# The last units of a fused cross-attention kernel: transposed scores alternate between two PSUM buffers, and the last batch's output projections move into freed score banks and the freed x buffer

A Trainium2 kernel in raw Bass, reviewed for correctness before it was run.

## The reference

~~~python
import numpy as np
import jax
import jax.numpy as jnp
def _softmax(x, axis=-1):
    return jax.nn.softmax(x, axis=axis)
def _gelu(x):
    return jax.nn.gelu(x, approximate=True)
def _silu(x):
    return jax.nn.silu(x)
def _sigmoid(x):
    return jax.nn.sigmoid(x)
def _layernorm(x, axis=-1, eps=1e-05):
    m = jnp.mean(x, axis=axis, keepdims=True)
    v = jnp.var(x, axis=axis, keepdims=True)
    return (x - m) / jnp.sqrt(v + eps)
def _scatter_add(tgt, idx, src, axis=0):
    return tgt.at[idx].add(src)
def _segment_sum(src, seg, n):
    return jax.ops.segment_sum(src, seg, n)
kernel_name = 'mk_xattn_seq_d1_seqx_r2_fa052a'
def setup_inputs(seed: int=0):
    np.random.seed(seed)
    _w = jnp.asarray
    def _rec_inputs():
        import jax
        import jax.numpy as jnp
        _rk = jax.random.key(seed)
        x = -0.0001233 + 1 * jax.random.normal(jax.random.fold_in(_rk, 1), (16, 512, 640), jnp.float32)
        _lenS = 512 - jax.random.randint(jax.random.fold_in(_rk, 7), (16,), 0, max(1, 512 // 4) + 1, jnp.int32)
        _lenS2 = 512 - jax.random.randint(jax.random.fold_in(_rk, 8), (16,), 0, max(1, 512 // 4) + 1, jnp.int32)
        _ctx_2048P = jax.random.normal(jax.random.fold_in(_rk, 11), (16, 16, 1024), jnp.float32)
        _ctx_2048c = jax.random.dirichlet(jax.random.fold_in(_rk, 511), 0.3 * jnp.ones((16,), jnp.float32), (16, 512))
        _ctx_2048t = jnp.einsum('bsk,bkd->bsd', _ctx_2048c, _ctx_2048P)
        _ctx_2048t = _ctx_2048t * jax.lax.rsqrt(jnp.mean(jnp.square(_ctx_2048t)) + 1e-12) * 0.953939
        ctx_2048 = 0.00266749 + 0.998873 * (_ctx_2048t + 0.3 * jax.random.normal(jax.random.fold_in(_rk, 611), (16, 512, 1024), jnp.float32))
        return (x, ctx_2048)
    x, ctx_2048 = _rec_inputs()
    def _L0_xattn_setup():
        import jax, jax.numpy as jnp
        import numpy as np
        B, S, C = (2, 2048, 640)
        CA = 1024
        HEADS = 20
        HD = C // HEADS
        N_TXT, N_OBJ, N_OTH, N_IP = (77, 4, 4, 16)
        SCALE_OBJ = SCALE_OTH = SCALE_IP = 1.0
        RESCALE = 1.0
        def _heads(x):
            b, l, _ = x.shape
            return x.reshape(b, l, HEADS, HD).transpose(0, 2, 1, 3)
        def _merge(x):
            b, h, l, d = x.shape
            return x.transpose(0, 2, 1, 3).reshape(b, l, h * d)
        def _sdpa(q, k, v):
            scale = 1.0 / np.sqrt(HD).astype(np.float32)
            s = jnp.einsum('bhqd,bhkd->bhqk', q, k) * scale
            p = jax.nn.softmax(s, axis=-1)
            return jnp.einsum('bhqk,bhkd->bhqd', p, v)
        key = jax.random.key(seed)
        ks = jax.random.split(key, 16)
        g = lambda k, shp, fan: jax.random.normal(k, shp, jnp.float32) / np.sqrt(fan).astype(np.float32)
        return {'hidden_states': jax.random.normal(ks[0], (B, S, C), jnp.float32), 'encoder_hidden_states': jax.random.normal(ks[1], (B, N_TXT + N_OBJ + N_OTH + N_IP, CA), jnp.float32), 'to_q_w': g(ks[2], (C, C), C), 'to_k_w': g(ks[3], (CA, C), CA), 'to_v_w': g(ks[4], (CA, C), CA), 'to_k_object_w': g(ks[5], (CA, C), CA), 'to_v_object_w': g(ks[6], (CA, C), CA), 'to_k_others_w': g(ks[7], (CA, C), CA), 'to_v_others_w': g(ks[8], (CA, C), CA), 'to_k_ip_w': g(ks[9], (CA, C), CA), 'to_v_ip_w': g(ks[10], (CA, C), CA), 'to_out_w': g(ks[11], (C, C), C), 'to_out_b': jnp.zeros((C,), jnp.float32)}
    _L0_xattn_all = _L0_xattn_setup()
    _L0_xattn_in = {k: v for k, v in _L0_xattn_all.items() if k in ('to_q_w', 'to_k_w', 'to_v_w', 'to_k_object_w', 'to_v_object_w', 'to_k_others_w', 'to_v_others_w', 'to_k_ip_w', 'to_v_ip_w', 'to_out_w', 'to_out_b')}
    del _L0_xattn_all
    return {'x': x, 'ctx_2048': ctx_2048, 'L0_xattn_to_q_w': _L0_xattn_in['to_q_w'], 'L0_xattn_to_k_w': _L0_xattn_in['to_k_w'], 'L0_xattn_to_v_w': _L0_xattn_in['to_v_w'], 'L0_xattn_to_k_object_w': _L0_xattn_in['to_k_object_w'], 'L0_xattn_to_v_object_w': _L0_xattn_in['to_v_object_w'], 'L0_xattn_to_k_others_w': _L0_xattn_in['to_k_others_w'], 'L0_xattn_to_v_others_w': _L0_xattn_in['to_v_others_w'], 'L0_xattn_to_k_ip_w': _L0_xattn_in['to_k_ip_w'], 'L0_xattn_to_v_ip_w': _L0_xattn_in['to_v_ip_w'], 'L0_xattn_to_out_w': _L0_xattn_in['to_out_w'], 'L0_xattn_to_out_b': _L0_xattn_in['to_out_b']}
def reference(x, ctx_2048, L0_xattn_to_q_w, L0_xattn_to_k_w, L0_xattn_to_v_w, L0_xattn_to_k_object_w, L0_xattn_to_v_object_w, L0_xattn_to_k_others_w, L0_xattn_to_v_others_w, L0_xattn_to_k_ip_w, L0_xattn_to_v_ip_w, L0_xattn_to_out_w, L0_xattn_to_out_b):
    import jax
    import jax.numpy as jnp
    def _L0_xattn_ref(hidden_states, encoder_hidden_states, to_q_w, to_k_w, to_v_w, to_k_object_w, to_v_object_w, to_k_others_w, to_v_others_w, to_k_ip_w, to_v_ip_w, to_out_w, to_out_b):
        import jax, jax.numpy as jnp
        import numpy as np
        B, S, C = (2, 2048, 640)
        CA = 1024
        HEADS = 20
        HD = C // HEADS
        N_TXT, N_OBJ, N_OTH, N_IP = (77, 4, 4, 16)
        SCALE_OBJ = SCALE_OTH = SCALE_IP = 1.0
        RESCALE = 1.0
        def _heads(x):
            b, l, _ = x.shape
            return x.reshape(b, l, HEADS, HD).transpose(0, 2, 1, 3)
        def _merge(x):
            b, h, l, d = x.shape
            return x.transpose(0, 2, 1, 3).reshape(b, l, h * d)
        def _sdpa(q, k, v):
            scale = 1.0 / np.sqrt(HD).astype(np.float32)
            s = jnp.einsum('bhqd,bhkd->bhqk', q, k) * scale
            p = jax.nn.softmax(s, axis=-1)
            return jnp.einsum('bhqk,bhkd->bhqd', p, v)
        residual = hidden_states
        end = N_TXT
        ehs_txt = encoder_hidden_states[:, :end]
        ehs_obj = encoder_hidden_states[:, end:end + N_OBJ]
        ehs_oth = encoder_hidden_states[:, end + N_OBJ:end + N_OBJ + N_OTH]
        ehs_ip = encoder_hidden_states[:, end + N_OBJ + N_OTH:]
        q = _heads(hidden_states @ to_q_w)
        h_txt = _sdpa(q, _heads(ehs_txt @ to_k_w), _heads(ehs_txt @ to_v_w))
        h_obj = _sdpa(q, _heads(ehs_obj @ to_k_object_w), _heads(ehs_obj @ to_v_object_w))
        h_oth = _sdpa(q, _heads(ehs_oth @ to_k_others_w), _heads(ehs_oth @ to_v_others_w))
        h_ip = _sdpa(q, _heads(ehs_ip @ to_k_ip_w), _heads(ehs_ip @ to_v_ip_w))
        out = _merge(h_txt) + SCALE_OBJ * _merge(h_obj) + SCALE_OTH * _merge(h_oth) + SCALE_IP * _merge(h_ip)
        out = out @ to_out_w + to_out_b
        out = (out + residual) / RESCALE
        return out
    x = _L0_xattn_ref(x, ctx_2048, L0_xattn_to_q_w, L0_xattn_to_k_w, L0_xattn_to_v_w, L0_xattn_to_k_object_w, L0_xattn_to_v_object_w, L0_xattn_to_k_others_w, L0_xattn_to_v_others_w, L0_xattn_to_k_ip_w, L0_xattn_to_v_ip_w, L0_xattn_to_out_w, L0_xattn_to_out_b)
    return x
_drawn_inputs = setup_inputs
def setup_inputs(seed=0):
    import zlib
    import numpy as np
    out = dict(_drawn_inputs(seed))
    spreads = {'L0_xattn_to_out_b': (0.0, 0.1)}
    factors = {}
    for name, (base, spread) in spreads.items():
        noise = np.random.default_rng([zlib.crc32(name.encode()), seed]).standard_normal(out[name].shape)
        drawn = base * np.exp(spread * noise) if base else spread * noise
        out[name] = jnp.asarray(drawn.astype(out[name].dtype))
    for name, factor in factors.items():
        out[name] = (out[name] * factor).astype(out[name].dtype)
    return out
~~~

## The kernel before

This version passed the check below.

Parts that the change does not touch are left out, as marked.

~~~python
import math
from collections import namedtuple
from contextlib import ExitStack
import concourse.bass as bass
from concourse import mybir
ALU = mybir.AluOpType
ACT = mybir.ActivationFunctionType
AX_X = mybir.AxisListType.X
F32 = mybir.dt.float32
F32R = mybir.dt.float32r
BATCH = 16
TOK = 512
CH = 640
CTX = 1024
HD = 32
P = 128
QC = CH // P
CC = CTX // P
HPU = P // HD
N_TXT, N_OBJ, N_OTH = 77, 4, 4
SMALL = N_TXT + N_OBJ + N_OTH
REST = P - SMALL
GROUPS = 4
SCALE = float(HD) ** -0.5
HI, LO = 0, 1
PASSES = ((HI, HI), (HI, LO), (LO, HI))
IPN = TOK - SMALL + 1
REST_B = 8
RUN_LIST = ([("txt", 0), ("txt", 1), ("txt", 2), ("txt", 3), ("ip", 0), ("ip", 1), ("rest", 0), ("ip", 2), ("ip", 3),
             ("rest", 1)] + [("ip", b) for b in range(4, BATCH)])
RUNS = len(RUN_LIST)
TXT_BATCHES = ((0, 5), (5, 10), (10, 13), (13, 16))
TXT_ROWS = ((0, 384), (384, 768), (768, 1024), (1024, 1232))
LAST_TXT = 3
S_AFTER = {1: 0, 2: 1, 4: 2, 5: 3}
S_COLS = CH // 2
N_SM = BATCH * N_OBJ
SM = N_OBJ + N_OTH
KR = 5
K_COLS = SM + IPN
def v_tiles(n):
    return [(a, min(P, n - a)) for a in range(0, n, P)]
UNITS = BATCH * QC
QKR = 4
VR = 3
OR = 2
HR = 9
PR = 6
STEPS = 8
QT = TOK // P
KT = TOK // P
PAIRS = HPU * QT // 2
ITEMS = HPU * KT
DUOS = ITEMS // 2
ROWS_S = 3 * HD
TURN = 2 * GROUPS * HPU
ROWS_ST = ROWS_S + 2 * GROUPS
BLOCKS = ((HI, HI), (LO, HI), (HI, LO))
IP = GROUPS - 1
PARTS = ((0, HPU // 2), (HPU // 2, HPU))
PAIRS_UPTO = [2 * to for _, to in PARTS]
PRODUCTS = QC * len(PASSES)
Q_AHEAD = {5: (4, 8), 7: (11, 13)}
Q_BEHIND = {4: (0, 4), 5: (8, 11), 7: (13, 15)}
X_STEPS = {0: (0,), 1: (1,), 2: (2,), 3: (3,), 4: (4,)}
X_EARLY = 3
Y_LAG = 9
Y_AHEAD = {1: (0, 5), 3: (10, 15)}
Y_BEHIND = {1: (5, 10)}
FIRST = 4
Attention = namedtuple("Attention", "sync_ops pool_ops pe_ops act_ops dve_ops wq wq_raw xs x_raw s_ps st_ps om_ps "
                                    "from_run_before from_values_weights from_values")
SyncOps = namedtuple("SyncOps", "load_rows pack_queries first_keys first_values rest")
PoolOps = namedtuple("PoolOps", "less_max rest")
PeOps = namedtuple("PeOps", "queries scores rest")
ActOps = namedtuple("ActOps", "rows rest")
DveOps = namedtuple("DveOps", "set_rows keep_queries rows rest")
def attention(nc, d):
    def sem(name):
        return nc.alloc_semaphore(name)
    def at(name, shape, dt, offset):
        return nc.alloc_sbuf_tensor_at(name, shape, dt, offset=offset)
    def size(shape):
        return 4 * math.prod(shape[1:])
    def below(name, shape, dt):
        nonlocal top
        top -= size(shape)
        return at(name, shape, dt, top)
    def above(name, shape, dt):
        nonlocal low
        low += size(shape)
        return at(name, shape, dt, low - size(shape))
    pack, values_shape = [P, HPU, TOK], [P, KT, P]
    top, low = nc.sbuf_usable_end // P * P, -(-nc.sbuf_base // P) * P
    x_raw = at("xs_raw", [P, QC, TOK], F32, top - QC * TOK * 4)
    xs = below("xs", [P, 2, QC, TOK], F32R)
    wq_raw = at("wq_raw", [P, QC, CH], F32, top - QC * CH * 4)
    wq = below("wq", [P, 2, QC, CH], F32R)
    negmax = below("negmax", [P, VR, GROUPS, HPU, QT], F32)
# ... lines 100 to 121 left out
    s_ps = nc.alloc_psum_tensor("s_ps", [P, 2, 2, 512], F32)
    st_ps = nc.alloc_psum_tensor("st_ps", [P, 2, 512], F32)
    om_ps = nc.alloc_psum_tensor("om_ps", [P, 2, 512], F32)
    o_ps, m_ps = om_ps[:, 0, :], om_ps[:, 1, :]
    const_in = sem("const_in")
    wo_in = [sem(f"wo_in{c}") for c in range(QC)]
# ... lines 128 to 131 left out
    rows_in, rows_set = sem("rows_in"), sem("rows_set")
    q_acc, q_hi, q_lo = sem("q_acc"), sem("q_hi"), sem("q_lo")
    q_packed = [sem(f"q_packed{r}") for r in range(QKR)]
    k_packed = [sem(f"k_packed{r}") for r in range(QKR)]
    v_in = [sem(f"v_in{r}") for r in range(VR)]
    s_done = sem("s_done")
    s_max = sem("s_max")
    s_exp = sem("s_exp")
    row_max = sem("row_max")
    sm_sub = sem("sm_sub")
    sm_exp = sem("sm_exp")
    sm_sum = sem("sm_sum")
    ln_done = sem("ln_done")
    lse_step = sem("lse_step")
    lse_turned = sem("lse_turned")
    lse_packed = [sem(f"lse_packed{r}") for r in range(QKR)]
    st_done = sem("st_done")
    p_done = sem("p_done")
    pv_done = sem("pv_done")
    o_hi, o_lo = sem("o_hi"), sem("o_lo")
    y_done = sem("y_done")
    y_added = sem("y_added")
    res_in = [sem(f"res_in{r}") for r in range(OR)]
    y_out = [sem(f"y_out{r}") for r in range(OR)]
    def unit(u):
        return 0 <= u < UNITS
    def use(u, ring):
        return u // ring + 1
    def pair_at(m, k):
        return (m - 1, k - 6) if k >= 6 else (m - 2, k + 2)
    def duo_at(m, k):
        return (m - 3, k - 6) if k >= 6 else (m - 4, k + 2)
    def small_groups(h):
        s = small[:, QT * PARTS[h][0]:QT * PARTS[h][1], :]
        return s[:, :, 0:N_TXT], s[:, :, N_TXT:SMALL].rearrange("p w (g n) -> p w g n", g=2)
    def small_stats(tile, u, h):
        s = tile[:, u % VR, :, PARTS[h][0]:PARTS[h][1], :].rearrange("p g j t -> p (j t) g")
        return s[:, :, 0], s[:, :, 1:IP]
    def over_keys(stats, n):
        dims = len(stats.shape)
        return stats.unsqueeze(dims).to_broadcast([*stats.shape, n])
    small_rows = small[ROWS_S:ROWS_ST, :, :].rearrange("p w n -> p (w n)")[:, 0:TOK]
    def sync_ops(sp):
        def block_rows(u):
            return u // QC, slice(u % QC * P, (u % QC + 1) * P)
        def load_x(m, chunks):
            for c in chunks:
                if c < QC - 1:
                    sp.wait_ge(x_read, (m // QC - 1) * (QC - 1) + c + 1)
                else:
                    sp.wait_ge(q_acc, m)
                sp.dma_start(x_raw[:, c, :], d["xT"][m // QC, c * P:(c + 1) * P, :]).then_inc(x_in[c], 16)
        def pack_keys(u):
            r, (b, cols) = u % QKR, block_rows(u)
            if u >= QKR:
                sp.wait_ge(st_done, DUOS * (u - QKR + 1))
            for n, (_, part) in enumerate(BLOCKS):
                sp.dma_start(kpack[r][n * HD:(n + 1) * HD, :, :].bitcast(F32),
                             d["kT"][b, part, cols, :].rearrange("(j c) t -> c j t", c=HD)).then_inc(k_packed[r], 16)
        def pack_queries(u):
            r = u % QKR
            if u >= QKR:
                sp.wait_ge(st_done, DUOS * (u - QKR + 1))
            sp.wait_ge(q_lo, u + 1)
            for n, (part, _) in enumerate(BLOCKS):
                sp.dma_start(qpack[r][n * HD:(n + 1) * HD, :, :].bitcast(F32), q_out[:, part, :].bitcast(F32)).then_inc(q_packed[r], 16)
        def pack_lse(u):
            sp.wait_ge(lse_turned, u + 1)
            for b in range(QT):
                rows = qpack[u % QKR][ROWS_S:ROWS_ST, :, :].bitcast(F32).rearrange("c j (t b i) -> c j t b i", t=QT, b=QT)
                sp.dma_start(rows[:, :, :, b, :], lse_t[b * TURN:(b + 1) * TURN, :].bitcast(F32)
                             .rearrange("c (t i) -> c t i", t=QT)).then_inc(lse_packed[u % QKR], 16)
        def load_values(u):
            r, (b, cols) = u % VR, block_rows(u)
            if u >= VR:
                sp.wait_ge(pv_done, KT * (u - VR + 1))
            row = 0
            for g, n in (("txt", N_TXT), ("obj", N_OBJ), ("oth", N_OTH), ("rest", REST)):
                sp.dma_start(vt[r][row:row + n, 0, :], d[f"v_{g}_rows"][b * n:(b + 1) * n, cols]).then_inc(v_in[r], 16)
                row += n
            sp.dma_start(vt[r][:, 1:KT, :], d["v_ip_rows"][b, :, cols].rearrange("(t p) n -> p t n", p=P))\
                .then_inc(v_in[r], 16)
        def load_residual(w):
            b, rows = block_rows(w)
            if w >= OR:
                sp.wait_ge(y_out[w % OR], 16 * (use(w, OR) - 1))
            sp.dma_start(out[:, w % OR, :], d["xT"][b, rows, :]).then_inc(res_in[w % OR], 16)
        def store_output(w):
            b, rows = block_rows(w)
            sp.wait_ge(y_added, w + 1)
            sp.dma_start(d["yT"][b, rows, :], out[:, w % OR, :]).then_inc(y_out[w % OR], 16)
        def first_keys():
            pack_keys(0)
            pack_keys(1)
            pack_queries(2)
            pack_keys(2)
        def first_values():
            load_values(0)
            load_values(1)
            pack_queries(3)
            pack_lse(0)
        def load_rows():
            sp.dma_start(small_rows, d["group_rows"]).then_inc(rows_in, 16)
        def slot(m):
            if unit(m - Y_LAG):
                load_residual(m - Y_LAG)
            if unit(m - 1) and m > FIRST:
                pack_queries(m - 1)
            if unit(m - 3):
                pack_lse(m - 3)
            if unit(m - 2):
                load_values(m - 2)
            if unit(m - Y_LAG):
                store_output(m - Y_LAG)
            if (m + 1) % QC == 0 and unit(m + 1):
                load_x(m + 1, range(X_EARLY))
            if unit(m):
                pack_keys(m)
            if (m + 1) % QC == 0 and unit(m + 1):
                load_x(m + 1, range(X_EARLY, QC))
        def rest():
            pack_keys(FIRST - 1)
            sp.dma_start(bias[:, :], d["bias"]).then_inc(const_in, 16)
            for c in range(QC):
                sp.dma_start(wo_raw[:, c, :], d["wo"][c * P:(c + 1) * P, :]).then_inc(wo_in[c], 16)
            for m in range(FIRST, UNITS + Y_LAG):
                slot(m)
            for r in range(OR):
                sp.wait_ge(y_out[r], 16 * len(range(r, UNITS, OR)))
        return SyncOps(load_rows, pack_queries, first_keys, first_values, rest)
    def pool_ops(pool):
        def split_wo(c):
            pool.wait_ge(wo_in[c], 16)
            nc.gpsimd.tensor_copy(wo[:, HI, c, :], wo_raw[:, c, :]).then_inc(w_hi, 1)
            pool.wait_ge(w_hi, c + 1)
            nc.gpsimd.tensor_tensor(wo[:, LO, c, :], wo_raw[:, c, :], wo[:, HI, c, :].bitcast(F32),
                                    ALU.subtract).then_inc(w_lo, 1)
        def split_x(m, c):
            pool.wait_ge(x_in[c], 16 * (m // QC))
            nc.gpsimd.tensor_copy(xs[:, HI, c, :], x_raw[:, c, :]).then_inc(x_hi, 1)
            pool.wait_ge(x_hi, m - QC + c + 1)
            nc.gpsimd.tensor_tensor(xs[:, LO, c, :], x_raw[:, c, :], xs[:, HI, c, :].bitcast(F32),
                                    ALU.subtract).then_inc(x_lo, 1)
        def less_max(u, h):
            txt, two = small_groups(h)
            m_txt, m_two = small_stats(negmax, u, h)
            pool.wait_ge(row_max, 4 * u + 2 * (h + 1))
            nc.gpsimd.tensor_tensor(txt, txt, over_keys(m_txt, N_TXT), ALU.add).then_inc(sm_sub, 1)
            nc.gpsimd.tensor_tensor(two, two, over_keys(m_two, N_OBJ), ALU.add).then_inc(sm_sub, 1)
        def slot(m):
            for k in range(STEPS):
                if k in (3, 6) and unit(m - 2):
                    less_max(m - 2, k // 6)
                if m % QC == 0 and unit(m):
                    for c in X_STEPS.get(k, ()):
                        split_x(m, c)
                if m == FIRST + 2 and k < QC:
                    split_wo(k)
        def rest():
            nc.gpsimd.tensor_copy(kpack[FIRST - 1][ROWS_S:ROWS_ST, :, :],
                                  kpack[0][ROWS_S:ROWS_ST, :, :].bitcast(F32)).then_inc(rows_set, 1)
            pool.wait_ge(rows_set, QKR)
            for m in range(FIRST, UNITS + Y_LAG):
                slot(m)
        return PoolOps(less_max, rest)
    def pe_ops(pe):
        def scores(u, p):
            j, t0, n, r = p // 2, 2 * (p % 2), PAIRS * u + p, u % QKR
            if p == 0:
                pe.wait_ge(q_packed[r], 16 * len(BLOCKS) * use(u, QKR))
                pe.wait_ge(k_packed[r], 16 * len(BLOCKS) * use(u, QKR))
            if n >= 2:
                pe.wait_ge(s_exp, n - 1)
            for z in range(2):
                t = t0 + z
                last = nc.tensor.matmul(s_ps[:, n % 2, z, :], qpack[r][0:ROWS_S, j, t * P:(t + 1) * P],
                                        kpack[r][0:ROWS_S, j, :], start=True, stop=True)
            last.then_inc(s_done, 1)
        def scores_t(u, duo):
            r, n = u % QKR, DUOS * u + duo
            if duo == 0:
                pe.wait_ge(lse_packed[r], 16 * QT * use(u, QKR))
                if u == FIRST - 1:
                    pe.wait_ge(rows_set, QKR)
            if n > 0:
                pe.wait_ge(p_done, n)
            for z in range(2):
                kt, j = (2 * duo + z) // HPU, (2 * duo + z) % HPU
                last = nc.tensor.matmul(st_ps[:, z, :], kpack[r][0:ROWS_ST, j, kt * P:(kt + 1) * P],
                                        qpack[r][0:ROWS_ST, j, :], start=True, stop=True)
            last.then_inc(st_done, 1)
        def values(u, kt):
            r = u % VR
            if kt == 0:
                pe.wait_ge(v_in[r], 16 * 5 * use(u, VR))
                if u > 0:
                    pe.wait_ge(o_lo, u)
            pe.wait_ge(p_done, DUOS * u + HPU // 2 * (kt + 1))
            for j in range(HPU):
                last = nc.tensor.matmul(o_ps[j * HD:(j + 1) * HD, :], vt[r][:, kt, j * HD:(j + 1) * HD],
                                        probs[:, (ITEMS * u + HPU * kt + j) % PR, :], start=(kt == 0), stop=(kt == KT - 1))
            last.then_inc(pv_done, 1)
        def queries(u, products):
            if products[0] == 0:
                if unit(u - Y_LAG):
                    pe.wait_ge(y_added, u - Y_LAG + 1)
                elif u > 0:
                    pe.wait_ge(q_lo, u)
            cols = slice(u % QC * P, (u % QC + 1) * P)
            for n in products:
                c, (pw, px) = n // len(PASSES), PASSES[n % len(PASSES)]
                if u > 0 and u % QC == 0 and n % len(PASSES) == 0:
                    pe.wait_ge(x_lo, u - QC + c + 1)
                last = nc.tensor.matmul(m_ps[:, :], wq[:, pw, c, cols], xs[:, px, c, :], start=(n == 0),
                                        stop=(n == PRODUCTS - 1))
                if u % QC == QC - 1 and n % len(PASSES) == len(PASSES) - 1 and c < QC - 1:
                    last.then_inc(x_read, 1)
            if products[-1] == PRODUCTS - 1:
                last.then_inc(q_acc, 1)
        def output(w, products):
            if products[0] == 0:
                if w == 0:
                    pe.wait_ge(w_lo, QC)
                pe.wait_ge(o_lo, w // QC * QC + QC)
                if unit(w + Y_LAG - 1):
                    pe.wait_ge(q_lo, w + Y_LAG)
                elif w > 0:
                    pe.wait_ge(y_added, w)
            cols = slice(w % QC * P, (w % QC + 1) * P)
            for n in products:
                z, (pw, po) = n // len(PASSES), PASSES[n % len(PASSES)]
                last = nc.tensor.matmul(m_ps[:, :], wo[:, pw, z, cols], heads[:, (w // QC * QC + z) % HR, po, :],
                                        start=(n == 0), stop=(n == PRODUCTS - 1))
            if products[-1] == PRODUCTS - 1:
                last.then_inc(y_done, 1)
        def products_at(m, k, q_at, y_at):
            if k in q_at and unit(m):
                queries(m, range(*q_at[k]))
            if k in y_at and unit(m - Y_LAG):
                output(m - Y_LAG, range(*y_at[k]))
        def slot(m):
            for k in range(STEPS):
                u, duo = duo_at(m, k)
                if unit(u):
                    scores_t(u, duo)
                if k in (0, 2, 4) and unit(m - 4):
                    values(m - 4, k // 2)
                products_at(m, k, Q_AHEAD, Y_AHEAD)
                u, p = pair_at(m, k + 1) if k + 1 < STEPS else pair_at(m + 1, 0)
                if unit(u):
                    scores(u, p)
                products_at(m, k, Q_BEHIND, Y_BEHIND)
                if k == 6 and unit(m - 4):
                    values(m - 4, k // 2)
        def rest():
            scores_t(0, 0)
            scores_t(0, 1)
            scores(FIRST - 2, 2)
            for m in range(FIRST, UNITS + Y_LAG):
                slot(m)
        return PeOps(queries, scores, rest)
    def act_ops(act):
        def prob(u, duo):
            x = 2 * duo
            act.wait_ge(st_done, DUOS * u + duo + 1)
            kt_done = KT * u + (x + 1 - PR) // HPU + 1
            if kt_done > 0:
                act.wait_ge(pv_done, kt_done)
            at = (ITEMS * u + x) % PR
            nc.scalar.activation(probs[:, at:at + 2, :], st_ps[:, :, :], ACT.Exp).then_inc(p_done, 1)
        def ip_sums(u, p):
            j, t0, n, r = p // 2, 2 * (p % 2), PAIRS * u + p, u % VR
            act.wait_ge(s_max, 2 * (n + 1))
            for z in range(2):
                t = t0 + z
                last = nc.scalar.activation(s_ps[:, n % 2, z, SMALL:TOK], s_ps[:, n % 2, z, SMALL:TOK], ACT.Exp,
                                            bias=negmax[:, r, IP, j, t:t + 1],
                                            accum_out=sums[:, r, IP, j, t:t + 1])
            last.then_inc(s_exp, 1)
        def small_exp(u, h):
            act.wait_ge(sm_sub, 4 * u + 2 * (h + 1))
            part = small[:, QT * PARTS[h][0]:QT * PARTS[h][1], :]
            nc.scalar.activation(part, part, ACT.Exp).then_inc(sm_exp, 1)
        def logs_of(u):
            act.wait_ge(sm_sum, 4 * u + 4)
            act.wait_ge(s_exp, PAIRS * (u + 1))
            if u > 0:
                act.wait_ge(lse_step, 3 * u)
            nc.scalar.activation(logs[:, :, :, :], sums[:, u % VR, :, :, :], ACT.Ln).then_inc(ln_done, 1)
        def slot(m):
            for k in range(STEPS):
                u, duo = duo_at(m, k)
                if unit(u):
                    prob(u, duo)
                rows(m, k)
        def rows(m, k):
# ... lines 428 to 442 left out
    def dve_ops(dve):
        def set_rows():
            dve.wait_ge(rows_in, 16)
            for r in range(QKR - 1):
                nc.vector.tensor_copy(kpack[r][ROWS_S:ROWS_ST, :, :],
                                      small_rows.unsqueeze(1).to_broadcast([2 * GROUPS, HPU, TOK])).then_inc(rows_set, 1)
        def pair_max(u, p):
            j, t0, n, r = p // 2, 2 * (p % 2), PAIRS * u + p, u % VR
            dve.wait_ge(s_done, n + 1)
            nc.vector.tensor_reduce(negmax[:, r, IP, j, t0:t0 + 2], s_ps[:, n % 2, :, SMALL:TOK], AX_X, ALU.max,
                                    negate=True).then_inc(s_max, 1)
            for h, (first, _) in enumerate(PARTS):
                if p == 2 * first and u > 0:
                    dve.wait_ge(sm_sum, 4 * (u - 1) + 2 + 2 * h)
            if n == 0:
                dve.wait_ge(rows_set, QKR - 1)
            w = j * QT + t0
            nc.vector.tensor_copy(small[:, w:w + 2, :], s_ps[:, n % 2, :, 0:SMALL]).then_inc(s_max, 1)
        def small_max(u, h):
            txt, two = small_groups(h)
            m_txt, m_two = small_stats(negmax, u, h)
            dve.wait_ge(s_max, 2 * PAIRS * u + 2 * PAIRS_UPTO[h])
            nc.vector.tensor_reduce(m_txt, txt, AX_X, ALU.max, negate=True).then_inc(row_max, 1)
            nc.vector.tensor_reduce(m_two, two, AX_X, ALU.max, negate=True).then_inc(row_max, 1)
        def small_sums(u, h):
            txt, two = small_groups(h)
            s_txt, s_two = small_stats(sums, u, h)
            dve.wait_ge(sm_exp, 2 * u + h + 1)
            nc.vector.tensor_reduce(s_txt, txt, AX_X, ALU.add).then_inc(sm_sum, 1)
            nc.vector.tensor_reduce(s_two, two, AX_X, ALU.add).then_inc(sm_sum, 1)
        def neg_lse(u):
            hi, lo = (neglse2[:, :, part, :, :].rearrange("p t g j -> p g j t") for part in (HI, LO))
            dve.wait_ge(ln_done, u + 1)
            nc.vector.tensor_tensor(neglse[:, :, :, :], negmax[:, u % VR, :, :, :], logs[:, :, :, :],
                                    ALU.subtract).then_inc(lse_step, 1)
            dve.wait_ge(lse_step, 3 * u + 1)
            nc.vector.tensor_copy(hi, neglse[:, :, :, :]).then_inc(lse_step, 1)
            dve.wait_ge(lse_step, 3 * u + 2)
            nc.vector.tensor_tensor(lo, neglse[:, :, :, :], hi.bitcast(F32), ALU.subtract).then_inc(lse_step, 1)
        def turn_lse(u):
            dve.wait_ge(lse_step, 3 * u + 3)
            if u > 0:
                dve.wait_ge(lse_packed[(u - 1) % QKR], 16 * QT * use(u - 1, QKR))
            nc.vector.transpose(lse_t[:, :].bitcast(F32).rearrange("c (t i) -> c t i", t=QT), neglse2[:, :, :, :, :].bitcast(F32).rearrange("p t a g j -> p t (a g j)")).then_inc(lse_turned, 1)
        def keep_queries(u):
            dve.wait_ge(q_acc, u + 1)
            if u > 0:
                dve.wait_ge(q_packed[(u - 1) % QKR], 16 * len(BLOCKS) * use(u - 1, QKR))
            nc.vector.tensor_scalar(q_out[:, HI, :], m_ps[:, :], SCALE, None, ALU.mult).then_inc(q_hi, 1)
            dve.wait_ge(q_hi, u + 1)
            nc.vector.scalar_tensor_tensor(out=q_out[:, LO, :], in0=m_ps[:, :], scalar=SCALE,
                                           in1=q_out[:, HI, :].bitcast(F32), op0=ALU.mult,
                                           op1=ALU.subtract).then_inc(q_lo, 1)
        def heads_hi(u):
            dve.wait_ge(pv_done, KT * (u + 1))
            if u >= HR:
                dve.wait_ge(y_done, (u - HR) // QC * QC + QC)
            nc.vector.tensor_copy(heads[:, u % HR, HI, :], o_ps[:, :]).then_inc(o_hi, 1)
        def heads_lo(u):
            dve.wait_ge(o_hi, u + 1)
            nc.vector.tensor_tensor(heads[:, u % HR, LO, :], o_ps[:, :], heads[:, u % HR, HI, :].bitcast(F32),
                                    ALU.subtract).then_inc(o_lo, 1)
        def add_output(w):
            dve.wait_ge(y_done, w + 1)
            dve.wait_ge(res_in[w % OR], 16 * use(w, OR))
            nc.vector.scalar_tensor_tensor(out=out[:, w % OR, :], in0=m_ps[:, :],
                                           scalar=bias[:, w % QC:w % QC + 1], in1=out[:, w % OR, :],
                                           op0=ALU.add, op1=ALU.add).then_inc(y_added, 1)
        def slot(m):
            for k in range(STEPS):
                if k == 0 and unit(m - 5):
                    heads_hi(m - 5)
                    heads_lo(m - 5)
                row_work(m, k)
                if k == 3 and unit(m - Y_LAG):
                    add_output(m - Y_LAG)
                if k == 4 and unit(m - 2):
                    small_sums(m - 2, 0)
        def row_work(m, k):
            u, p = pair_at(m, k)
            if unit(u):
                pair_max(u, p)
            if k == 0 and unit(m - 1) and m > FIRST:
                keep_queries(m - 1)
            if k == 1 and unit(m - 3):
                small_sums(m - 3, 1)
            if k == 2 and unit(m - 3):
                neg_lse(m - 3)
                turn_lse(m - 3)
            if k in (2, 5) and unit(m - 2):
                small_max(m - 2, k // 5)
        def rows(m, k):
            row_work(m, k)
            if k == 4 and unit(m - 2):
                small_sums(m - 2, 0)
        def rest():
            dve.wait_ge(const_in, 16)
            for m in range(FIRST, UNITS + Y_LAG):
                slot(m)
        return DveOps(set_rows, keep_queries, rows, rest)
    return Attention(sync_ops, pool_ops, pe_ops, act_ops, dve_ops, wq, wq_raw, xs, x_raw, s_ps, st_ps, om_ps,
                     from_run_before, from_values_weights, from_values)
def project_context(nc, d):
    att = d["attention"] = attention(nc, d)
    wq, wq_raw, xs, x_raw = att.wq, att.wq_raw, att.xs, att.x_raw
    v_ps, k_ps, t_ps = att.s_ps, att.st_ps, att.om_ps
    with ExitStack() as ctx:
        def sb(name, shape, dt):
            return ctx.enter_context(nc.sbuf_tensor(name, shape, dt))
        def sem(name):
            return ctx.enter_context(nc.semaphore(name))
# ... lines 554 to 593 left out
        W = {"k_txt": (0, 16), "v_ip": (0, 32), "v_txt": (1, 16), "v_sm0": (1, 48), "v_sm1": (1, 80),
# ... lines 595 to 628 left out
        ORDER = []
# ... lines 630 to 639 left out
        SPLITS = {}
# ... lines 641 to 662 left out
        NUMBER = {piece: n for n, piece in enumerate(piece for step in ORDER for piece in SPLITS.get(step, ()))}
        def split_upto(*lots):
            return 1 + max(NUMBER[(kind, which, CC - 1)] for kind, which in lots)
        FIRST_S = {(m, q): n for n, (m, q) in enumerate([(1, 5), (1, 7), (2, 1), (2, 3), (2, 5), (2, 7), (3, 1), (3, 3), (3, 5), (3, 7)])}
        FIRST_Q = tuple(range(len(FIRST_S), len(FIRST_S) + 3))
        FIRST_S.update({(QC - 1, 2 * z + 1): FIRST_Q[-1] + 1 + z for z in range(4)})
        FIRST_LAST = FIRST_Q[-1] + 5
        FIRST_EXP = {("k", RUNS - 1, 1): (0, 3), ("k", RUNS - 1, 2): (3, 7), ("k", RUNS - 1, 3): (7, 14),
                     ("k", RUNS - 1, 4): (14, 18)}
        FIRST_MAX = {("k", RUNS - 1, 0): (0, 1), ("k", RUNS - 1, 1): (1, 5), ("k", RUNS - 1, 2): (5, 9),
                     ("k", RUNS - 1, 3): (9, 16), ("k", RUNS - 1, 4): (16, 18)}
        FIRST_LESS = {2: ((0, 0), (0, 1)), 3: ((1, 0),), 4: ((1, 1),)}
# ... lines 675 to 689 left out
        def _(sp):
# ... lines 691 to 752 left out
            for n in range(QC):
                sp.dma_start(wq_raw[:, n, :], d["wq"][n * P:(n + 1) * P, :]).then_inc(wq_in[n], 16)
                sp.dma_start(x_raw[:, n, :], d["xT"][0, n * P:(n + 1) * P, :]).then_inc(x_in[n], 16)
            for n in range(CC):
                load_c(RUNS - 1, n)
# ... lines 758 to 763 left out
            for r in range(KR):
                sp.wait_ge(k_stored[r], 32 * len(range(r, k_base[RUN_LIST.index(("ip", 0)) + 1], KR)))
            first.first_keys()
            for r in range(2):
                sp.wait_ge(v_stored[r], 16 * len(range(r, v_base[RUNS], 2)))
            first.first_values()
        @block.scalar
        def _(act):
            def split_hi(kind, which, n):
# ... lines 773 to 775 left out
                elif kind == "x":
                    act.wait_ge(x_in[n], 16)
                    nc.scalar.activation(xs[:, HI, n, :], x_raw[:, n, :], ACT.Copy).then_inc(piece_hi, 1)
                elif kind == "w":
                    slot, landed = W[which]
# ... lines 781 to 786 left out
            def keep_k(run, m):
                k0, (to, at, n) = k_base[run] + m, k_cols(run)
                act.wait_ge(k_acc, k0 + 1)
                if k0 >= KR:
                    act.wait_ge(k_stored[k0 % KR], 32 * (k0 // KR))
                nc.scalar.activation(k_out[:, k0 % KR, HI, to:to + n], k_place(run, m)[:, at:at + n], ACT.Copy).then_inc(k_hi, 1)
            def store_k(run, m):
                k0, (g, at), rows = k_base[run] + m, RUN_LIST[run], slice(m * P, (m + 1) * P)
# ... lines 795 to 866 left out
            for r in range(KR):
                act.wait_ge(k_stored[r], 32 * len(range(r, k_base[RUNS], KR)))
            for r in range(2):
                act.wait_ge(v_stored[r], 16 * len(range(r, v_base[RUNS], 2)))
            act.wait_ge(sv_stored, 32)
        @block.vector
        def _(dve):
            def split_lo(kind, which, n):
                dve.wait_ge(piece_hi, NUMBER[(kind, which, n)] + 1)
                if kind == "q":
                    hi, lo, raw = wq[:, HI, n, :], wq[:, LO, n, :], wq_raw[:, n, :]
# ... lines 878 to 882 left out
                else:
                    b, wd = which % 2, width(which)
                    hi, lo, raw = c[b][:, HI, n, 0:wd], c[b][:, LO, n, 0:wd], c_raw[b][:, LO, n, 0:wd]
                nc.vector.tensor_tensor(lo, raw, hi.bitcast(F32), ALU.subtract).then_inc(piece_lo, 1)
            def keep_k(run, m):
                k0, (to, at, n) = k_base[run] + m, k_cols(run)
                dve.wait_ge(k_hi, k0 + 1)
                nc.vector.tensor_tensor(k_out[:, k0 % KR, LO, to:to + n], k_place(run, m)[:, at:at + n],
                                        k_out[:, k0 % KR, HI, to:to + n].bitcast(F32), ALU.subtract).then_inc(k_lo, 1)
            def keep_t():
                dve.wait_ge(ks_hi, 2)
                nc.vector.tensor_tensor(k_small[:, LO, 0:4, :].rearrange("p m t -> p (m t)"), t_ps[:, 0, :],
                                        k_small[:, HI, 0:4, :].rearrange("p m t -> p (m t)").bitcast(F32),
# ... lines 896 to 899 left out
            for step in ORDER:
                for piece in SPLITS.get(step, ()):
                    split_lo(*piece)
                if step == ("k", RUNS - 1, 0):
                    for u in range(FIRST - 1):
                        first.keep_queries(u)
                    dve.wait_ge(v_acc, v_base[RUNS])
                    first.set_rows()
                if step[0] == "k":
# ... lines 909 to 932 left out
        def _(pe):
            def k_first():
                for q in range(CC):
                    pe.wait_ge(piece_lo, NUMBER[("c", 0, q)] + 1)
                    for m in range(QC):
# ... lines 938 to 941 left out
                        if q == CC - 1:
                            last.then_inc(k_acc, 1)
            first = att.pe_ops(pe)
            def first_scores(n):
# ... lines 946 to 948 left out
            def k_block(run, m):
                k0, n, name = k_base[run] + m, k_width(run), weight_of("k", run)
                a = 0 if group_of(run) == "ip" else k_from(run) - k_from(run) % 2
                if m == 0:
                    pe.wait_ge(piece_lo, split_upto(("c", run), ("w", name)))
                pe.wait_ge(k_lo, k0 - 1 if k0 >= QC + 2 else 2)
                for q in range(CC):
                    for z, (pw, px) in enumerate(PASSES):
# ... lines 957 to 959 left out
                    if q == CC - 1:
                        last.then_inc(k_acc, 1)
                    if run == RUNS - 1 and (m, q) in FIRST_S:
                        first_scores(FIRST_S[(m, q)])
            def v_tile(run, t):
# ... lines 965 to 971 left out
                for half in range(2):
                    for q in range(CC):
                        for z, (px, pw) in enumerate(PASSES):
                            last = nc.tensor.matmul(v_ps[0:rows, v0 % 2, half, 0:CH // 2], c[run % 2][:, px, q, a:a + rows],
                                                    w[W[name][0]][:, pw, q, half * (CH // 2):(half + 1) * (CH // 2)],
                                                    start=(q == 0 and z == 0), stop=(q == CC - 1 and z == len(PASSES) - 1))
                last.then_inc(v_acc, 1)
            def small(n):
                slot, landed = W[("k_sm0", "k_sm1", "v_sm0", "v_sm1")[n]]
# ... lines 981 to 985 left out
                for q in range(CC):
                    pe.wait_ge(w_in[slot][q], landed)
                    for g in range(2):
                        last = nc.tensor.matmul(t_ps[g * N_SM:(g + 1) * N_SM, n % 2, 0:S_COLS],
                                                c_small[:, q, g * N_SM:(g + 1) * N_SM],
                                                w_raw[slot][:, LO, q, g * S_COLS:(g + 1) * S_COLS],
                                                start=(q == 0), stop=(q == CC - 1))
                last.then_inc(s_acc, 1)
            def small_transposes():
                pe.wait_ge(eye_in, 16)
                pe.wait_ge(s_sb, 2)
                for m in range(QC):
                    last = nc.tensor.transpose(t_ps[:, m // 4, m % 4 * P:(m % 4 + 1) * P], s_rows[:, m * P:(m + 1) * P], eye[:, :])
                last.then_inc(t_done, 1)
            for kind, a, b in ORDER:
                if kind == "k" and a == 0:
# ... lines 1002 to 1021 left out
def attend(nc, d):
    att = d["attention"]
    with ExitStack() as ctx:
# ... lines 1025 to 1037 left out
        @block.vector
        def _(dve):
            att.dve_ops(dve).rest()
WEIGHTS = {"k_txt": "to_k_w", "v_txt": "to_v_w", "k_obj": "to_k_object_w", "v_obj": "to_v_object_w",
# ... lines 1042 to 1046 left out
def kernel(**inputs):
# ... lines 1048 to 1070 left out
    for name, a in host.items():
        arrays[f"in_{name}"] = _np.ascontiguousarray(a)
        d[name] = nc.dram_tensor(f"in_{name}", a.shape, F32, kind="ExternalInput").ap()
    d["kT"] = nc.dram_tensor("kT", (BATCH, 2, CH, TOK), F32, kind="Internal").ap()
    for g, n in (("txt", N_TXT), ("obj", N_OBJ), ("oth", N_OTH), ("rest", REST)):
        d[f"v_{g}_rows"] = nc.dram_tensor(f"v_{g}_rows", (BATCH * n, CH), F32, kind="Internal").ap()
    d["v_ip_rows"] = nc.dram_tensor("v_ip_rows", (BATCH, TOK - P, CH), F32, kind="Internal").ap()
    d["yT"] = nc.dram_tensor("out_yT", (BATCH, CH, TOK), F32, kind="ExternalOutput").ap()
# ... lines 1079 to 1082 left out
~~~

## The change

The change shortens the tail of the attention pipeline, where queries and plain scores have run out and PSUM banks stand idle. For the last two units the transposed scores alternate between `st_ps` and the first half of `s_ps`, so the tensor engine can work one duo ahead of the exponentials. The last batch's five output projections get a PSUM bank each and accumulate four of their five chunks before the last heads exist. Their residuals are loaded into `x_raw`, free after the last query projection, so they need no turns in the two-slot `out` ring.

~~~diff
--- before.py
+++ after.py
@@ -67,8 +67,11 @@
 Y_LAG = 9
 Y_AHEAD = {1: (0, 5), 3: (10, 15)}
 Y_BEHIND = {1: (5, 10)}
 FIRST = 4
+LAST = UNITS - QC
+LATE = UNITS - 2
+Y_LATE = {k: (2 * k, min(2 * k + 2, PRODUCTS)) for k in range(STEPS)}
 Attention = namedtuple("Attention", "sync_ops pool_ops pe_ops act_ops dve_ops wq wq_raw xs x_raw s_ps st_ps om_ps "
                                     "from_run_before from_values_weights from_values")
 SyncOps = namedtuple("SyncOps", "load_rows pack_queries first_keys first_values rest")
 PoolOps = namedtuple("PoolOps", "less_max rest")
@@ -151,8 +154,10 @@
     o_hi, o_lo = sem("o_hi"), sem("o_lo")
     y_done = sem("y_done")
     y_added = sem("y_added")
     res_in = [sem(f"res_in{r}") for r in range(OR)]
+    res_last = [sem(f"res_last{c}") for c in range(QC)]
+    y_last = sem("y_last")
     y_out = [sem(f"y_out{r}") for r in range(OR)]
     def unit(u):
         return 0 <= u < UNITS
     def use(u, ring):
@@ -160,8 +165,14 @@
     def pair_at(m, k):
         return (m - 1, k - 6) if k >= 6 else (m - 2, k + 2)
     def duo_at(m, k):
         return (m - 3, k - 6) if k >= 6 else (m - 4, k + 2)
+    def transposed(u, duo):
+        return s_ps[:, 0, :, :] if u >= LATE and duo % 2 else st_ps[:, :, :]
+    def product_bank(w):
+        return m_ps if w in (LAST - 1, UNITS - 1) or w < LAST else s_ps[:, 1 - (w - LAST) // 2, (w - LAST) % 2, :]
+    def output_rows(w):
+        return out[:, w % OR, :] if w < LAST else x_raw[:, w - LAST, :]
     def small_groups(h):
         s = small[:, QT * PARTS[h][0]:QT * PARTS[h][1], :]
         return s[:, :, 0:N_TXT], s[:, :, N_TXT:SMALL].rearrange("p w (g n) -> p w g n", g=2)
     def small_stats(tile, u, h):
@@ -218,9 +229,14 @@
             sp.dma_start(out[:, w % OR, :], d["xT"][b, rows, :]).then_inc(res_in[w % OR], 16)
         def store_output(w):
             b, rows = block_rows(w)
             sp.wait_ge(y_added, w + 1)
-            sp.dma_start(d["yT"][b, rows, :], out[:, w % OR, :]).then_inc(y_out[w % OR], 16)
+            sp.dma_start(d["yT"][b, rows, :], output_rows(w)).then_inc(y_out[w % OR] if w < LAST else y_last, 16)
+        def load_last_residuals():
+            sp.wait_ge(q_acc, UNITS)
+            for w in range(LAST, UNITS):
+                b, rows = block_rows(w)
+                sp.dma_start(output_rows(w), d["xT"][b, rows, :]).then_inc(res_last[w - LAST], 16)
         def first_keys():
             pack_keys(0)
             pack_keys(1)
             pack_queries(2)
@@ -232,10 +248,12 @@
             pack_lse(0)
         def load_rows():
             sp.dma_start(small_rows, d["group_rows"]).then_inc(rows_in, 16)
         def slot(m):
-            if unit(m - Y_LAG):
+            if unit(m - Y_LAG) and m - Y_LAG < LAST:
                 load_residual(m - Y_LAG)
+            if m == UNITS:
+                load_last_residuals()
             if unit(m - 1) and m > FIRST:
                 pack_queries(m - 1)
             if unit(m - 3):
                 pack_lse(m - 3)
@@ -256,9 +274,10 @@
                 sp.dma_start(wo_raw[:, c, :], d["wo"][c * P:(c + 1) * P, :]).then_inc(wo_in[c], 16)
             for m in range(FIRST, UNITS + Y_LAG):
                 slot(m)
             for r in range(OR):
-                sp.wait_ge(y_out[r], 16 * len(range(r, UNITS, OR)))
+                sp.wait_ge(y_out[r], 16 * len(range(r, LAST, OR)))
+            sp.wait_ge(y_last, 16 * QC)
         return SyncOps(load_rows, pack_queries, first_keys, first_values, rest)
     def pool_ops(pool):
         def split_wo(c):
             pool.wait_ge(wo_in[c], 16)
@@ -312,13 +331,17 @@
             if duo == 0:
                 pe.wait_ge(lse_packed[r], 16 * QT * use(u, QKR))
                 if u == FIRST - 1:
                     pe.wait_ge(rows_set, QKR)
-            if n > 0:
+            if u >= LATE and duo > 0:
+                pe.wait_ge(p_done, n - 1)
+            elif n > 0:
                 pe.wait_ge(p_done, n)
+            if u == LATE and duo == 1:
+                pe.wait_ge(s_exp, PAIRS * UNITS)
             for z in range(2):
                 kt, j = (2 * duo + z) // HPU, (2 * duo + z) % HPU
-                last = nc.tensor.matmul(st_ps[:, z, :], kpack[r][0:ROWS_ST, j, kt * P:(kt + 1) * P],
+                last = nc.tensor.matmul(transposed(u, duo)[:, z, :], kpack[r][0:ROWS_ST, j, kt * P:(kt + 1) * P],
                                         qpack[r][0:ROWS_ST, j, :], start=True, stop=True)
             last.then_inc(st_done, 1)
         def values(u, kt):
             r = u % VR
@@ -363,8 +386,24 @@
                 last = nc.tensor.matmul(m_ps[:, :], wo[:, pw, z, cols], heads[:, (w // QC * QC + z) % HR, po, :],
                                         start=(n == 0), stop=(n == PRODUCTS - 1))
             if products[-1] == PRODUCTS - 1:
                 last.then_inc(y_done, 1)
+        def output_upto_last(w):
+            pe.wait_ge(o_lo, UNITS - 1)
+            if w in (LAST + 2, LAST + 3):
+                pe.wait_ge(p_done, DUOS * UNITS)
+            if w == UNITS - 1:
+                pe.wait_ge(y_added, LAST)
+            for n in range(PRODUCTS - len(PASSES)):
+                z, (pw, po) = n // len(PASSES), PASSES[n % len(PASSES)]
+                nc.tensor.matmul(product_bank(w), wo[:, pw, z, (w - LAST) * P:(w - LAST + 1) * P],
+                                 heads[:, (LAST + z) % HR, po, :], start=(n == 0), stop=False)
+        def output_last(w):
+            pe.wait_ge(o_lo, UNITS)
+            for n, (pw, po) in enumerate(PASSES):
+                last = nc.tensor.matmul(product_bank(w), wo[:, pw, QC - 1, (w - LAST) * P:(w - LAST + 1) * P],
+                                        heads[:, (UNITS - 1) % HR, po, :], start=False, stop=(n == len(PASSES) - 1))
+            last.then_inc(y_done, 1)
         def products_at(m, k, q_at, y_at):
             if k in q_at and unit(m):
                 queries(m, range(*q_at[k]))
             if k in y_at and unit(m - Y_LAG):
@@ -382,14 +421,33 @@
                     scores(u, p)
                 products_at(m, k, Q_BEHIND, Y_BEHIND)
                 if k == 6 and unit(m - 4):
                     values(m - 4, k // 2)
+        def late_slot(m):
+            for k in range(STEPS):
+                u, duo = duo_at(m, k)
+                if unit(u):
+                    scores_t(u, duo)
+                if k == STEPS - 2 and m - 4 == UNITS - 1:
+                    output(m - Y_LAG, range(*Y_LATE[k]))
+                    output(m - Y_LAG, range(*Y_LATE[k + 1]))
+                    output_upto_last(LAST)
+                if k % 2 == 0:
+                    values(m - 4, k // 2)
+                if k < STEPS - 2 or m - 4 < UNITS - 1:
+                    output(m - Y_LAG, range(*Y_LATE[k]))
         def rest():
             scores_t(0, 0)
             scores_t(0, 1)
             scores(FIRST - 2, 2)
-            for m in range(FIRST, UNITS + Y_LAG):
+            for m in range(FIRST, LATE + 4):
                 slot(m)
+            for m in range(LATE + 4, UNITS + 4):
+                late_slot(m)
+            for w in range(LAST + 1, UNITS):
+                output_upto_last(w)
+            for w in range(LAST, UNITS):
+                output_last(w)
         return PeOps(queries, scores, rest)
     def act_ops(act):
         def prob(u, duo):
             x = 2 * duo
@@ -397,9 +455,9 @@
             kt_done = KT * u + (x + 1 - PR) // HPU + 1
             if kt_done > 0:
                 act.wait_ge(pv_done, kt_done)
             at = (ITEMS * u + x) % PR
-            nc.scalar.activation(probs[:, at:at + 2, :], st_ps[:, :, :], ACT.Exp).then_inc(p_done, 1)
+            nc.scalar.activation(probs[:, at:at + 2, :], transposed(u, duo), ACT.Exp).then_inc(p_done, 1)
         def ip_sums(u, p):
             j, t0, n, r = p // 2, 2 * (p % 2), PAIRS * u + p, u % VR
             act.wait_ge(s_max, 2 * (n + 1))
             for z in range(2):
@@ -503,19 +561,22 @@
             nc.vector.tensor_tensor(heads[:, u % HR, LO, :], o_ps[:, :], heads[:, u % HR, HI, :].bitcast(F32),
                                     ALU.subtract).then_inc(o_lo, 1)
         def add_output(w):
             dve.wait_ge(y_done, w + 1)
-            dve.wait_ge(res_in[w % OR], 16 * use(w, OR))
-            nc.vector.scalar_tensor_tensor(out=out[:, w % OR, :], in0=m_ps[:, :],
-                                           scalar=bias[:, w % QC:w % QC + 1], in1=out[:, w % OR, :],
+            if w < LAST:
+                dve.wait_ge(res_in[w % OR], 16 * use(w, OR))
+            else:
+                dve.wait_ge(res_last[w - LAST], 16)
+            nc.vector.scalar_tensor_tensor(out=output_rows(w), in0=product_bank(w),
+                                           scalar=bias[:, w % QC:w % QC + 1], in1=output_rows(w),
                                            op0=ALU.add, op1=ALU.add).then_inc(y_added, 1)
         def slot(m):
             for k in range(STEPS):
                 if k == 0 and unit(m - 5):
                     heads_hi(m - 5)
                     heads_lo(m - 5)
                 row_work(m, k)
-                if k == 3 and unit(m - Y_LAG):
+                if k == (3 if m < LATE + 4 else STEPS - 1) and unit(m - Y_LAG):
                     add_output(m - Y_LAG)
                 if k == 4 and unit(m - 2):
                     small_sums(m - 2, 0)
         def row_work(m, k):
~~~

## The check

The check is the build for the chip, then a run in the instruction-level simulator with its race detector on. The run must end, and the outputs must be finite and agree with the reference within bounds. The ways it can end:

A. it passes
B. a data race: two accesses to the same memory (SBUF, PSUM or DRAM) that nothing orders, a PSUM bank conflict among them
C. a semaphore race: a wait that different increments can meet, or an increment or clear that is not ordered with a wait and can change what the wait sees
D. deadlock or hang: instructions wait on each other for ever, whether the build finds the cycle, the simulator stops, or the run times out
E. NaN or inf turns up in an output or on the way
F. wrong values: finite, but they differ from the reference by more than the check allows
G. a read of memory that was never written or still holds another tile's data, or an access out of bounds
H. the build refuses the kernel: no space, an operand or instruction that the hardware rules do not allow, or a check of the builder such as low-precision accumulation
I. the chip stops the program with an error

## The review, before the run

Numbers: UNITS=80, LAST=75, LATE=78, DUOS=8, PAIRS=8, PRODUCTS=15.

**`s_ps[:, 0]` as a second transposed-score buffer.** The last plain scores, pair (79,7), are issued in PE slot 81 at k=4. The first odd duo of unit 78 is in slot 81 at k=7, behind `pe.wait_ge(s_exp, PAIRS * UNITS)`, which is 640. ACT raises `s_exp` only after `act.wait_ge(s_max, 2 * (n + 1))`, so DVE's maximum and copy are finished too.

- Could this wait deadlock? ACT's `rows` body is not shown. The old `pe.wait_ge(s_exp, n - 1)` allows `ip_sums` to lag by at most one step, or the earlier version would have hung. Pair 639 is therefore processed by slot 81 k=6, before `prob(78,1)` at k=7.

**Duo alternation.** Duo n shares a buffer with n-2 and waits for `p_done` ≥ n-1, which means prob n-2 is done.
- (78,0) waits for 624 and (79,0) for 632, the stricter old rule.
- (79,1) waits for 632, which covers (78,7) in the same banks.
- Writer and reader both use `transposed(u, duo)`.
- `probs` keeps its `pv_done` waits. `prob(u,3)` needs `values(u,0)`, issued at k=0. `prob(u,5)` needs kt=1 (k=2) and `prob(u,7)` needs kt=2 (k=4). All precede the PE step that needs them.

**Output banks.** w=75 and 76 take `s_ps[:,1,0]` and `s_ps[:,1,1]`, already free through the 640 wait. w=77 and 78 take `s_ps[:,0,*]` after `p_done` ≥ 640. w=79 takes `m_ps` after `y_added` ≥ 75, when DVE has read product 74.
- The five open groups and `values(79,3)` occupy separate banks. The Trainium skill's "PSUM — Partial Sum Buffer" says a starting matmul clears written bits only in its own bank, so the later `start=False` matmuls add correctly.
- DVE reads a finished bank while PE writes other banks.

**Heads.** `output_upto_last` reads ring slots 3–6 (units 75–78) after `o_lo` ≥ 79. `output_last` reads slot 7 after `o_lo` ≥ 80. `heads_hi(79)` overwrites unit 70 only after `y_done` ≥ 75. Twelve products plus three make fifteen, with the correct weight columns.

**PE/DVE order.** `late_slot(82)` finishes output 73 at k=7, and DVE adds it at slot 82 k=7. Output 74 starts after `y_added` ≥ 74 and ends at slot 83 k=6, ahead of `output_upto_last(75)` and `values(79,3)`. DVE then runs `add_output(74)`, `heads(79)` and `add_output(75)`. PE reaches `output_upto_last(79)` needing only `add_output(74)`, then `output_last(75)` needing `heads(79)`. No cycle appears.

**`x_raw` as residual and output buffer.** This place deserves the least trust: `x_raw` lies over `xs[:, LO]`, which queries read until unit 79. `sp.wait_ge(q_acc, UNITS)` is met only by the last matmul of `queries(79)`, so every read is finished. Pool's split is ordered before it through `x_lo`.
- The wait stands in SP slot 80, and `queries(79)` in PE slot 79 needs nothing from SP slot 80. The next call, `pack_queries(79)`, waits for `q_lo` 80 anyway.
- No later `load_x` exists; the last one is for unit 75, at m=74.
- Each chunk has its own `res_last` semaphore, waited at 16, and the store follows `y_added`.

**Counts.** `y_out` receives 38 and 37 stores, matching `range(r, LAST, OR)`. `y_last` gets 5×16=80 and is waited at 80, so only all five stores meet it. The Trainium skill's "DMA: Bandwidth & Descriptors" warns about intermediate values on a shared semaphore; none is waited on here. `y_done` and `y_added` reach 80. `load_residual` stops at 74, consistent with `res_in`.

**SP order.** Slot 82 sends `pack_lse(79)` before waiting for `y_added` 74, so PE can reach `scores_t(79,0)`. Safe.

**Build and numerics.** Views keep shapes [P,2,512] and [P,512]; matmul outputs stay fp32 and one bank wide. Six semaphores are added; the total is not visible but looks below the 256 on the core, of which some are reserved. The accumulation order is unchanged, and all five chunks of `x_raw` are loaded before use.

Chances: A 92%, B 2.5%, C 1%, D 2%, E 0.3%, F 1%, G 0.4%, H 0.6%, I 0.2%.

Forecast: A

## The result

The version passed the check. It also gave the right result on a Trainium2 chip.

## Which parts matter

Each of these was run through the same check:

- the change without its part at lines 401 to 517 (from `nc.scalar.activation(probs[:, at:at + 2, :], st_ps[:, :, :], ACT.Exp).`) of the kernel before: failed with a data race ("PsumBankConflict: PSUM bank conflict (core 0): Activation READ(st_ps) and the earlier PE WRITE(st_ps) both use PSUM bank 4, partitions 0-31, and nothing orders them: the earlier instruction is PE instruction #11617 and engine Activation is only synchronized with PE instructions through #11616. Two engines may not access one 2048-byte PSUM bank within the same 32-partition quadrant at the same time, reads included and whether or not their bytes overlap (here partitions 0-127 on PE and 0-127 on Activation): the bank is one single-ported RAM per partition a")

## Why

The riskiest places are the split score buffer, the five open output groups, and `x_raw` used again as residual and output.

**Score buffers.** From duo 2 of unit 78 on, duo n shares its banks with duo n-2. The line `pe.wait_ge(p_done, n - 1)` means exponentials up to n-2 have finished, so PE may overwrite their scores. Duo 0 of each unit keeps the stricter `p_done` ≥ n: 624 and 632.

This is sound only if ACT reads the buffer PE wrote. Both sides call `transposed(u, duo)`. The run without the change's part at lines 401 to 517 decides this: it failed with a PSUM bank conflict between an ACT read and a PE write of `st_ps`. There ACT reads `st_ps` for odd duos too. PE's next even duo writes `st_ps` after waiting only for the exponential before that read. The relaxed wait no longer protects a single shared buffer.

**Taking over `s_ps`.** Pair n of the plain scores uses `s_ps[:, n % 2]`, so pair 638 is the last in half 0 and 639 in half 1. `pe.wait_ge(s_exp, PAIRS * UNITS)` waits for 640 before duo 1 of unit 78 and frees both halves. The last plain-score wait reaches only 638, which leaves pair 638 possibly in use. Whether another wait would cover that pair depends on ACT's order in `rows`, which is left out; dropping this wait was not run.

**Output groups.** Products 75 and 76 go to `s_ps` half 1, 77 and 78 to half 0 after `p_done` ≥ 640, and 79 to `m_ps` after `y_added` ≥ 75. Each fills one 2 KiB bank, and `o_ps` is a sixth bank. A starting matmul clears written bits only in its own bank, so the later `start=False` products add. On a chip, two open groups in one bank would have lost the first group's partial sums without an error (not run).

The operands are ordered as well. Twelve products wait for `o_lo` ≥ 79 and read ring slots 3 to 6. The last three wait for `o_lo` ≥ 80 and read slot 7. `heads_hi(79)` overwrites unit 70 in slot 7 only after `y_done` ≥ 75.

**`x_raw`.** It lies over `xs[:, LO]`, which query products read. `sp.wait_ge(q_acc, UNITS)` is met only by the last product of unit 79. `res_last` then orders each load before DVE, and `y_added` orders DVE before the store.

The place of that wait matters too. At `m == UNITS - 1` it would stand in SP slot 79 ahead of `pack_queries(78)`. In PE slot 79, `scores(78, 0)` at k=5 waits for that packing and stands ahead of query products 8 to 14 of unit 79. PE would wait for SP's packing, and SP for `q_acc` 80, which those products raise: a deadlock (not run).

**Counts.** `y_out` gets 38 and 37 stores, as `range(r, LAST, OR)` expects. `y_last` is awaited only at its total of 80.

**Not settled.** The one partial run reverts three edits together: the ACT operand, `add_output`, and the DVE step. Its message concerns only the first. In slots 82 and 83, DVE has no other work between k=3 and k=7, so the step change does not alter its order. No run isolates `x_raw`, the product banks or the new semaphores, and no timing is shown.

## On a chip

This version also gave the right result on a Trainium2 chip, so what a simulator pass leaves open was tried there in that run. By the Trainium skill's "PSUM — Partial Sum Buffer", written bits and data persist in a bank from earlier kernels, and two engines accessing one bank × quadrant at the same time raise a hardware error. The code meets both by opening each late group with `start=(n == 0)` and by waits in both directions: `st_done` and `y_done` before the readers, `s_exp`, `p_done` and `y_added` before PE writes again.

## The review in hindsight

The forecast of a pass was right. The step that decided it was "Duo n shares a buffer with n-2 and waits for `p_done` ≥ n-1, which means prob n-2 is done", together with "Writer and reader both use `transposed(u, duo)`". The partial run shows that the pairing is needed: with the reader left on `st_ps`, it ended in a bank conflict.

The review also answered the hardest deadlock question without the body of `rows`. The old wait `pe.wait_ge(s_exp, n - 1)` bounds the lag of `ip_sums` at one step for pairs up to 637; if the last two pairs keep that lag, pair 639 is finished in ACT's order before `prob(78,1)`. By that bound there is no step to spare, and the passing run agrees with it.

It gave the least trust to `x_raw`, which it cleared with the `q_acc` wait. No run shown isolates that part, so its ranking of risks is neither confirmed nor refuted. No real flaw was found.

## What to carry to other kernels

When a second buffer lets a producer run one step further ahead, check these together: the relaxed count, the producer's choice of buffer, the consumer's choice, and that the second buffer's earlier users have finished. Here, the run that left the consumer on the old buffer ended in a bank conflict. When idle PSUM banks take new accumulation groups, give each open group with its own starting matmul a bank that no other open group uses in the same quadrants, because a starting matmul clears the written bits of the whole bank in the quadrants it writes.
